# A change to a kernel

A Trainium2 kernel in Tile. Each change is traced through the code before it is run; then its result is given, and at the end why.

## The inputs

From the reference program:

~~~python
kernel_name = 'mk_decoder_preln_d1_seqx_r4_9d57a5'
~~~

The reference program's inputs, by name, type and shape:

~~~text
x: float32 [8, 256, 1024]
ctx_4096: float32 [8, 256, 1024]
L0_attn_Win: float32 [128, 1024]
L0_attn_bin: float32 [128]
L0_attn_ln1_w: float32 [4, 128]
L0_attn_ln1_b: float32 [4, 128]
L0_attn_phz_re: float32 [4, 128]
L0_attn_phz_im: float32 [4, 128]
L0_attn_lc_re: float32 [4, 128]
L0_attn_lc_im: float32 [4, 128]
L0_attn_sc_lin: float32 [4, 128]
L0_attn_ln2_w: float32 [4, 128]
L0_attn_ln2_b: float32 [4, 128]
L0_attn_W1: float32 [4, 512, 128]
L0_attn_b1: float32 [4, 512]
L0_attn_W2: float32 [4, 128, 512]
L0_attn_b2: float32 [4, 128]
L0_attn_lnl_w: float32 [128]
L0_attn_lnl_b: float32 [128]
L0_attn_Wout: float32 [1024, 128]
L0_attn_bout: float32 [1024]
L0_xattn_conv_w: float32 [1, 2, 7]
L0_xattn_bn_gamma: float32 [1]
L0_xattn_bn_beta: float32 [1]
L0_ffn_gate_w: float32 [1024, 8]
L0_ffn_expert_w: float32 [8, 1024, 1024]
~~~

## The kernel

This version passes the check below.

~~~python
from contextlib import ExitStack
import concourse.bass as bass
import concourse.tile as tile
from concourse import mybir
from concourse.masks import make_identity
from concourse._compat import with_exitstack
F32 = mybir.dt.float32
U8 = mybir.dt.uint8
I32 = mybir.dt.int32
AF = mybir.ActivationFunctionType
ALU = mybir.AluOpType
AX = mybir.AxisListType
P = 128
B, S, D = 8, 256, 1024
NT = B * S // P
DEPTH, DIM, DFF = 4, 128, 512
NK = D // P
NCH = 4
CT = 512
E = 8
EPS = 1e-5
TOPC = 154
DROP = S - TOPC
TILES = 5
CAP = TILES * P
META = 4
W = META + D
FAR = 1 << 20
SENT = -3.4028234663852886e38
TINY = 1e-30
TAPS = 7
PARTS = 4
GH = B * NK // PARTS
TRIALS = 5
SHARE = -0.2563
REACH = 0.6
SLOPE = 84.0
_COLS = {}
_at = 0
for _name, _n in (
    ("bin", 1), ("ln1_w", DEPTH), ("ln1_b", DEPTH), ("phz_re", DEPTH), ("phz_im", DEPTH),
    ("lc_re", DEPTH), ("lc_im", DEPTH), ("sc_lin", DEPTH), ("ln2_w", DEPTH), ("ln2_b", DEPTH),
    ("b1", DEPTH * 4), ("b2", DEPTH), ("lnl_w", 1), ("lnl_b", 1),
    ("conv_w", 2 * TAPS), ("bn_gamma", 1), ("bn_beta", 1),
):
    _COLS[_name] = (_at, _n)
    _at += _n
NVEC = _at
@with_exitstack
def decoder_kernel(ctx: ExitStack, tc: tile.TileContext, x, x_t, ctx_t, vecs, win_t, w1_t, w2_t, wout_t,
                   bout, gate_w, expert_w, out):
    nc = tc.nc
    const = ctx.enter_context(tc.tile_pool(name="const", bufs=1))
    until_routed = ctx.enter_context(ExitStack())
    xpool = until_routed.enter_context(tc.tile_pool(name="x", bufs=1, side="right"))
    maskp = ctx.enter_context(tc.tile_pool(name="mask", bufs=1))
    psum = ctx.enter_context(tc.tile_pool(name="psum", bufs=2, space=bass.MemoryType.PSUM))
    def ps_tp():
        return psum.tile([P, CT], F32, tag="tp", name="ps_tp", bufs=2)
    def ps_mm():
        return psum.tile([P, CT], F32, tag="mm", name="ps_mm", bufs=4)
    def ps_st():
        return psum.tile([P, CT], F32, tag="st", name="ps_st", bufs=2)
    ident = const.tile([P, P], F32, name="ident")
    make_identity(nc, ident)
    ones = const.tile([P, P], F32, name="ones")
    nc.gpsimd.memset(ones, 1.0)
    mean_w = const.tile([P, 1], F32, name="mean_w")
    nc.gpsimd.memset(mean_w, 1.0 / DIM)
    root = const.tile([P, NT // NCH], F32, name="minus_half")
    nc.gpsimd.memset(root, -0.5)
    center = const.tile([P, P], F32, name="center")
    nc.vector.tensor_scalar(center, ident, 1.0 / DIM, None, ALU.subtract)
    eps_t = const.tile([P, 1], F32, name="eps_t")
    nc.gpsimd.memset(eps_t, EPS)
    upper = const.tile([P, P], F32, name="upper")
    nc.gpsimd.memset(upper, 1.0)
    nc.gpsimd.affine_select(out=upper, in_=upper, pattern=[[1, P]], compare_op=ALU.is_gt, fill=0.0,
                            base=0, channel_multiplier=-1)
    def numbered(name, pattern, n, base=0, step=1):
        i = const.tile([P, n], I32, name=f"{name}_i")
        nc.gpsimd.iota(i, pattern=pattern, base=base, channel_multiplier=step)
        f = const.tile([P, n], F32, name=name)
        nc.gpsimd.tensor_copy(f, i)
        return f
    token = numbered("token", [[P, NT]], NT)
    myslot = numbered("myslot", [[P, E * TILES]], E * TILES)
    ebase = numbered("ebase", [[CAP, E]], E, step=0)
    spare = numbered("spare", [[1, 1]], 1, base=B * S)
    dram = ctx.enter_context(tc.tile_pool(name="dram", bufs=1, space=bass.MemoryType.DRAM))
    slots = dram.tile([E * CAP, W], F32, name="slots")
    normed_rows = dram.tile([B * S, D], F32, name="normed_rows")
    vec = const.tile([P, NVEC], F32, name="vec")
    nc.scalar.dma_start(out=vec, in_=vecs)
    gw = const.tile([P, NK, E], F32, name="gw")
    nc.scalar.dma_start(out=gw, in_=gate_w)
    bo = const.tile([P, D], F32, name="bo")
    nc.vector.memset(bo, 0.0)
    nc.scalar.dma_start(out=bo[0:1, :], in_=bout)
    def col(name, i=0):
        at, n = _COLS[name]
        return vec[:, at + i : at + i + 1]
    def cols(name):
        at, n = _COLS[name]
        return vec[:, at : at + n]
    xt = [xpool.tile([P, D], F32, tag=f"x{i}", name=f"x{i}") for i in range(NT)]
    zero = const.tile([P, W // 4], F32, name="zero")
    nc.gpsimd.memset(zero, 0.0)
    fills = []
    def after(ins, others, reason):
        for o in others:
            tc.add_manual_dep(ins, o.name, mybir.DependencyInfo(
                mybir.DependencyClass.Sync, mybir.DependencyReason.DATA), reason=reason)
    mask = maskp.tile([P, B, NK, S], U8, name="mask")
    def token_stats(pool, tiles):
        n = len(tiles)
        mv = pool.tile([P, n, 2], F32, tag="ts_mv", name="ts_mv", bufs=2)
        for q, t in enumerate(tiles):
            st = pool.tile([P, 2, 6], F32, tag="ts_st", name="ts_st", bufs=4)
            for g in range(2):
                nc.vector.bn_stats(st[:, g, :], t[:, g * CT : (g + 1) * CT])
            nc.vector.bn_aggr(mv[:, q, :], st)
        sd = pool.tile([P, n], F32, tag="ts_sd", name="ts_sd", bufs=2)
        nc.scalar.activation(sd, mv[:, :, 1], AF.Sqrt, bias=eps_t)
        rs = pool.tile([P, n], F32, tag="ts_rs", name="ts_rs", bufs=2)
        nc.vector.reciprocal(rs, sd)
        nm = pool.tile([P, n], F32, tag="ts_nm", name="ts_nm", bufs=2)
        nc.vector.scalar_tensor_tensor(nm, mv[:, :, 0], -1.0, rs, ALU.mult, ALU.mult)
        return rs, nm
    with ExitStack() as early:
        tkp = early.enter_context(tc.tile_pool(name="topk", bufs=1))
        with ExitStack() as dec:
            wp = dec.enter_context(tc.tile_pool(name="wdec", bufs=1))
            w1 = wp.tile([P, DEPTH, DFF], F32, name="w1")
            w2 = wp.tile([P, DEPTH, DFF // P, DIM], F32, name="w2")
            wo = wp.tile([P, D], F32, name="wo")
            b1 = wp.tile([P, DEPTH * 4], F32, name="b1f")
            shift = wp.tile([P, DEPTH + 1], F32, name="shift")
            def over_features(rb, rs):
                for q in range(4):
                    nc.tensor.transpose(rb[:, q * P : (q + 1) * P],
                                        rs[:, q : q + 1].to_broadcast([P, P]), ident)
            tabp = dec.enter_context(tc.tile_pool(name="tab", bufs=1))
            turn = tabp.tile([P, DEPTH, 2, S], F32, name="turn")
            turn_s = tabp.tile([P, DEPTH, 2, S], F32, name="turn_s")
            cosT, sinT = turn[:, :, 0, :], turn[:, :, 1, :]
            decay = tabp.tile([P, DEPTH], F32, name="decay")
            init_a = tabp.tile([P, DEPTH], F32, name="init_a")
            init_b = tabp.tile([P, DEPTH], F32, name="init_b")
            front = dec.enter_context(ExitStack())
            fp = front.enter_context(tc.tile_pool(name="front", bufs=2))
            win = fp.tile([P, NK, DIM], F32, name="win", bufs=1)
            nc.sync.dma_start(out=win, in_=win_t)
            xts = []
            for c in range(NCH):
                ts = []
                for g in range(2):
                    t = fp.tile([P, 4, CT], F32, tag="xT", name="xT", bufs=3)
                    nc.sync.dma_start(out=t, in_=x_t[c, :, 4 * g : 4 * g + 4, :])
                    ts.append(t)
                for i in range(4 * c, 4 * c + 4):
                    nc.scalar.dma_start(out=xt[i], in_=x[i * P : (i + 1) * P, :])
                xts.append(ts)
            nc.sync.dma_start(out=w1, in_=w1_t)
            nc.sync.dma_start(out=w2, in_=w2_t)
            nc.sync.dma_start(out=wo, in_=wout_t)
            with tc.tile_pool(name="tabtmp", bufs=1) as tt:
                def small(name):
                    return tt.tile([P, DEPTH], F32, tag=name, name=name)
                v = nc.vector
                pr, pi = cols("phz_re"), cols("phz_im")
                m0, m1, mg = small("m0"), small("m1"), small("mg")
                v.scalar_tensor_tensor(m0, pr, -1.0, pr, ALU.mult, ALU.max)
                v.scalar_tensor_tensor(m1, pi, -1.0, pi, ALU.mult, ALU.max)
                v.tensor_tensor(mg, m0, m1, ALU.max)
                some, none = small("some"), small("none")
                v.tensor_scalar(some, mg, TINY, None, ALU.is_ge)
                v.tensor_scalar(none, mg, TINY, None, ALU.is_lt)
                ms, inv = small("ms"), small("inv")
                v.tensor_scalar(ms, mg, TINY, None, ALU.max)
                v.reciprocal(inv, ms)
                v.tensor_tensor(inv, inv, some, ALU.mult)
                a, b = small("a"), small("b")
                v.tensor_tensor(a, pr, inv, ALU.mult)
                v.tensor_tensor(a, a, none, ALU.add)
                v.tensor_tensor(b, pi, inv, ALU.mult)
                n2, bb = small("n2"), small("bb")
                v.tensor_tensor(n2, a, a, ALU.mult)
                v.tensor_tensor(bb, b, b, ALU.mult)
                v.tensor_tensor(n2, n2, bb, ALU.add)
                n1, r0, r1 = small("n1"), small("r0"), small("r1")
                nc.scalar.activation(n1, n2, AF.Sqrt)
                v.reciprocal(r0, n1)
                v.tensor_tensor(r1, r0, r0, ALU.mult)
                v.tensor_tensor(r1, r1, n2, ALU.mult)
                v.tensor_scalar(r1, r1, -0.5, 1.5, ALU.mult, ALU.add)
                v.tensor_tensor(r1, r1, r0, ALU.mult)
                ur, ui = small("ur"), small("ui")
                v.tensor_tensor(ur, a, r1, ALU.mult)
                v.tensor_tensor(ui, b, r1, ALU.mult)
                mod = small("mod")
                v.tensor_tensor(mod, n2, r1, ALU.mult)
                v.tensor_tensor(mod, mod, mg, ALU.mult)
                nc.scalar.activation(decay, mod, AF.Tanh)
                lr, li, scl = cols("lc_re"), cols("lc_im"), cols("sc_lin")
                t0, t1 = small("t0"), small("t1")
                v.tensor_tensor(t0, lr, ur, ALU.mult)
                v.tensor_tensor(t1, li, ui, ALU.mult)
                v.tensor_tensor(t0, t0, t1, ALU.subtract)
                v.tensor_tensor(init_a, t0, scl, ALU.mult)
                t2, t3 = small("t2"), small("t3")
                v.tensor_tensor(t2, lr, ui, ALU.mult)
                v.tensor_tensor(t3, li, ur, ALU.mult)
                v.tensor_tensor(t2, t2, t3, ALU.add)
                v.scalar_tensor_tensor(init_b, t2, -1.0, scl, ALU.mult, ALU.mult)
                g = nc.gpsimd
                g.memset(cosT[:, :, 0:1], 1.0)
                g.memset(sinT[:, :, 0:1], 0.0)
                pc, ps = ur, ui
                n = 1
                while n < S:
                    lo, hi = slice(0, n), slice(n, 2 * n)
                    cb = pc.unsqueeze(2).to_broadcast([P, DEPTH, n])
                    sb = ps.unsqueeze(2).to_broadcast([P, DEPTH, n])
                    ta = tt.tile([P, DEPTH, S // 2], F32, tag="ta", name="ta", bufs=1)
                    tb = tt.tile([P, DEPTH, S // 2], F32, tag="tb", name="tb", bufs=1)
                    g.tensor_tensor(cosT[:, :, hi], cosT[:, :, lo], cb, ALU.mult)
                    g.tensor_tensor(ta[:, :, lo], sinT[:, :, lo], sb, ALU.mult)
                    g.tensor_tensor(cosT[:, :, hi], cosT[:, :, hi], ta[:, :, lo], ALU.subtract)
                    g.tensor_tensor(sinT[:, :, hi], sinT[:, :, lo], cb, ALU.mult)
                    g.tensor_tensor(tb[:, :, lo], cosT[:, :, lo], sb, ALU.mult)
                    g.tensor_tensor(sinT[:, :, hi], sinT[:, :, hi], tb[:, :, lo], ALU.add)
                    n *= 2
                    if n < S:
                        nc_, ns_ = small(f"pc{n}"), small(f"ps{n}")
                        q0 = small(f"pq{n}")
                        g.tensor_tensor(nc_, pc, pc, ALU.mult)
                        g.tensor_tensor(q0, ps, ps, ALU.mult)
                        g.tensor_tensor(nc_, nc_, q0, ALU.subtract)
                        g.tensor_tensor(ns_, pc, ps, ALU.mult)
                        g.tensor_tensor(ns_, ns_, ns_, ALU.add)
                        pc, ps = nc_, ns_
                for l in range(DEPTH):
                    g.tensor_scalar(turn_s[:, l], turn[:, l], col("sc_lin", l), None, ALU.mult)
            v = nc.vector
            off = fp.tile([P, NK], F32, name="off", bufs=1)
            v.tensor_reduce(off, win, AX.X, ALU.add)
            v.tensor_scalar(off, off, 1.0 / DIM, None, ALU.mult)
            v.tensor_tensor(win, win, off.unsqueeze(2).to_broadcast([P, NK, DIM]), ALU.subtract)
            om = ps_st()
            for k in range(NK):
                nc.tensor.matmul(out=om[:, 0:DIM], lhsT=ones, rhs=win[:, k, :], start=(k == 0),
                                 stop=(k == NK - 1))
            omm = fp.tile([P, DIM], F32, name="omm", bufs=1)
            v.tensor_scalar(omm, om[:, 0:DIM], 1.0 / D, None, ALU.mult)
            v.tensor_tensor(win, win, omm.unsqueeze(1).to_broadcast([P, NK, DIM]), ALU.subtract)
            bp = ps_st()
            nc.tensor.matmul(out=bp[:, 0:1], lhsT=center, rhs=col("bin"), start=True, stop=True)
            v.tensor_copy(shift[:, 0:1], bp[:, 0:1])
            h = []
            for c in range(NCH):
                mv = fp.tile([P, 4, 2], F32, tag="mv", name="mv")
                for q in range(4):
                    st = fp.tile([P, 2, 6], F32, tag="st", name="st", bufs=4)
                    for g in range(2):
                        v.bn_stats(st[:, g, :], xt[4 * c + q][:, g * CT : (g + 1) * CT])
                    v.bn_aggr(mv[:, q, :], st)
                ve = fp.tile([P, 4], F32, tag="ve0", name="ve0")
                v.tensor_scalar(ve, mv[:, :, 1], EPS, None, ALU.add)
                rs = fp.tile([P, 4], F32, tag="rs0", name="rs0")
                nc.gpsimd.tensor_tensor(rs, ve, root, ALU.pow)
                rb = ps_st()
                over_features(rb, rs)
                rbs = fp.tile([P, CT], F32, tag="rbs", name="rbs", bufs=1)
                nc.scalar.copy(rbs, rb)
                hps = ps_tp()
                for k in range(NK):
                    nc.tensor.matmul(out=hps, lhsT=win[:, k, :], rhs=xts[c][k // 4][:, k % 4, :],
                                     start=(k == 0), stop=(k == NK - 1))
                h0 = fp.tile([P, CT], F32, tag="h0", name="h0")
                v.tensor_tensor(h0, hps, rbs, ALU.mult)
                h.append(ps_mm())
                nc.tensor.matmul(out=h[c], lhsT=ident, rhs=h0, start=True, stop=True)
            t16 = fp.tile([P, 16], F32, name="t16", bufs=1)
            v.tensor_reduce(t16, w2.rearrange("p l k d -> p (l k) d"), AX.X, ALU.add)
            v.tensor_scalar(t16, t16, 1.0 / DIM, None, ALU.mult)
            for l in range(DEPTH):
                v.tensor_tensor(w2[:, l], w2[:, l], t16[:, 4 * l : 4 * l + 4].unsqueeze(2)
                                .to_broadcast([P, 4, DIM]), ALU.subtract)
            bp = ps_st()
            nc.tensor.matmul(out=bp[:, 0:DEPTH], lhsT=center, rhs=cols("b2"), start=True, stop=True)
            for l in range(DEPTH):
                v.tensor_tensor(shift[:, l + 1 : l + 2], shift[:, l : l + 1], bp[:, l : l + 1], ALU.add)
            bp = ps_st()
            for l in range(DEPTH):
                for f in range(4):
                    j = 4 * l + f
                    nc.tensor.matmul(out=bp[:, j : j + 1], lhsT=w1[:, l, f * P : (f + 1) * P],
                                     rhs=col("ln2_b", l), start=True, stop=True)
            v.tensor_tensor(b1, bp[:, 0 : 4 * DEPTH], cols("b1"), ALU.add)
            for l in range(DEPTH):
                v.tensor_scalar(w1[:, l], w1[:, l], col("ln2_w", l), None, ALU.mult)
            for g in range(2):
                o = slice(g * CT, (g + 1) * CT)
                bp = ps_st()
                nc.tensor.matmul(out=bp[0:1, :], lhsT=col("lnl_b"), rhs=wo[:, o], start=True,
                                 stop=True)
                v.tensor_tensor(bo[0:1, o], bo[0:1, o], bp[0:1, :], ALU.add)
                v.tensor_scalar(wo[:, o], wo[:, o], col("lnl_w"), None, ALU.mult)
            front.close()
            lp = dec.enter_context(tc.tile_pool(name="lay", bufs=2))
            def normed(c, l, tag):
                off = shift[:, l : l + 1]
                sq = lp.tile([P, CT], F32, tag="sq", name="sq")
                nc.scalar.activation(sq, h[c], AF.Square, bias=off)
                st = ps_st()
                for q in range(4):
                    nc.tensor.matmul(out=st[:, q : q + 1], lhsT=sq[:, q * P : (q + 1) * P], rhs=mean_w,
                                     start=True, stop=True)
                ve = lp.tile([P, 4], F32, tag="ve", name="ve", bufs=4)
                nc.vector.tensor_scalar(ve, st[:, 0:4], EPS, None, ALU.add)
                rs = lp.tile([P, 4], F32, tag="rs", name="rs", bufs=4)
                nc.gpsimd.tensor_tensor(rs, ve, root, ALU.pow)
                over_features(st, rs)
                rb = lp.tile([P, CT], F32, tag="rb", name="rb")
                nc.scalar.copy(rb, st)
                y = lp.tile([P, CT], F32, tag=tag, name=tag)
                nc.vector.scalar_tensor_tensor(y, h[c], off, rb, ALU.add, ALU.mult)
                return y
            def both(v, dims):
                return v.unsqueeze(dims).to_broadcast([P, 2, 2, S])
            for l in range(DEPTH):
                for c in range(NCH):
                    y = normed(c, l, "y")
                    s = lp.tile([P, 2, S], F32, tag="s", name="s")
                    nc.scalar.activation(s.rearrange("p a t -> p (a t)"), y, AF.Silu,
                                         bias=col("ln1_b", l), scale=col("ln1_w", l))
                    mi = lp.tile([P, 2, 2, S], F32, tag="mi", name="mi", bufs=2)
                    nc.vector.tensor_tensor(mi, both(s, 1), both(turn_s[:, l], 2), ALU.mult)
                    for a, ini in enumerate((init_a, init_b)):
                        for q in range(2):
                            nc.vector.tensor_tensor_scan(
                                mi[:, a, q, :], decay[:, l : l + 1].to_broadcast([P, S]),
                                mi[:, a, q, :], ini[:, l : l + 1], ALU.mult, ALU.add)
                    nc.vector.tensor_tensor(mi, mi, both(turn[:, l], 2), ALU.mult)
                    for a in range(2):
                        nc.tensor.matmul(out=h[c], lhsT=center,
                                         rhs=mi[:, a].rearrange("p q t -> p (q t)"),
                                         start=False, stop=(a == 1), skip_group_check=True)
                for c in range(NCH):
                    z = normed(c, l, "z")
                    fs = []
                    for f in range(DFF // P):
                        fps = ps_tp()
                        nc.tensor.matmul(out=fps, lhsT=w1[:, l, f * P : (f + 1) * P], rhs=z,
                                         start=True, stop=True)
                        ft = lp.tile([P, CT], F32, tag="f", name="f", bufs=5)
                        nc.scalar.activation(ft, fps, AF.Silu, bias=b1[:, 4 * l + f : 4 * l + f + 1])
                        fs.append(ft)
                    for f, ft in enumerate(fs):
                        nc.tensor.matmul(out=h[c], lhsT=w2[:, l, f, :], rhs=ft, start=False,
                                         stop=(f == DFF // P - 1), skip_group_check=True)
            for c in range(NCH):
                z = normed(c, DEPTH, "z")
                for q in range(4):
                    t = xt[4 * c + q]
                    for g in range(2):
                        o = slice(g * CT, (g + 1) * CT)
                        op = ps_tp()
                        nc.tensor.matmul(out=op, lhsT=z[:, q * P : (q + 1) * P], rhs=wo[:, o],
                                         start=True, stop=False)
                        nc.tensor.matmul(out=op, lhsT=ones, rhs=bo[:, o],
                                         start=False, stop=True)
                        nc.vector.tensor_tensor(t[:, o], t[:, o], op, ALU.add)
        v = nc.vector
        fails = tkp.tile([P, PARTS], F32, name="fails", bufs=1)
        place = tkp.tile([P, 8], F32, name="place", bufs=1)
        for r in range(8):
            nc.gpsimd.memset(place[:, r : r + 1], float(r + 1))
        power = tkp.tile([P, GH], F32, name="power", bufs=1)
        nc.gpsimd.memset(power, 0.5)
        def signs(n):
            return float(S - 2 * n)
        for hb in range(PARTS):
            ctx_h = tkp.tile([P, GH, S], F32, tag="ctx", name="ctx", bufs=2)
            for q in range(GH // 4):
                b, g = divmod(hb * (GH // 4) + q, 2)
                nc.sync.dma_start(out=ctx_h[:, 4 * q : 4 * q + 4, :].rearrange("p j c -> p (j c)"),
                                  in_=ctx_t[b, g])
            def small(name, n=1, dt=F32):
                shape = [P, GH] if n == 1 else [P, GH, n]
                return tkp.tile(shape, dt, tag=f"tk_{name}", name=f"tk_{name}", bufs=2)
            def pair(name, dt=F32):
                return tkp.tile([P, 2, GH], dt, tag=f"tk_{name}", name=f"tk_{name}", bufs=2)
            st = small("st", 6)
            for i in range(GH):
                v.bn_stats(st[:, i, :], ctx_h[:, i, :])
            sd = small("sd")
            v.tensor_scalar(sd, st[:, :, 2], 2.0 / S, TINY, ALU.mult, ALU.add)
            nc.gpsimd.tensor_tensor(sd, sd, power, ALU.pow)
            trial = pair("trial")
            ends = tkp.tile([P, 2, 2, GH], F32, tag="tk_ends", name="tk_ends", bufs=2)
            v.scalar_tensor_tensor(trial[:, 0], sd, -SHARE, st[:, :, 1], ALU.mult, ALU.subtract)
            v.scalar_tensor_tensor(ends[:, 0, 0], sd, REACH, trial[:, 0], ALU.mult, ALU.add)
            v.scalar_tensor_tensor(ends[:, 0, 1], sd, -REACH, trial[:, 0], ALU.mult, ALU.add)
            nc.gpsimd.memset(ends[:, 1, 0], signs(DROP - REACH * SLOPE))
            nc.gpsimd.memset(ends[:, 1, 1], signs(DROP + REACH * SLOPE))
            for n in range(TRIALS - 1):
                for i in range(GH):
                    junk = tkp.tile([P, S], F32, tag="tkj", name="tkj")
                    nc.scalar.activation(junk, ctx_h[:, i, :], AF.Sign, bias=trial[:, 0, i : i + 1],
                                         accum_out=trial[:, 1, i : i + 1])
                is_low, is_high = small("is_low", dt=U8), small("is_high", dt=U8)
                v.tensor_scalar(is_low, trial[:, 1], signs(DROP), None, ALU.is_gt)
                v.tensor_scalar(is_high, trial[:, 1], signs(DROP), None, ALU.is_le)
                for side, which in enumerate((is_low, is_high)):
                    v.copy_predicated(ends[:, :, side], which.unsqueeze(1).to_broadcast([P, 2, GH]),
                                      trial)
                aim = DROP + (3.5 if n == TRIALS - 2 else 2.5)
                wide, r, w = pair("wide"), small("r"), small("w")
                v.tensor_tensor(wide, ends[:, :, 1], ends[:, :, 0], ALU.subtract)
                v.reciprocal(r, wide[:, 1])
                v.scalar_tensor_tensor(w, ends[:, 1, 0], signs(aim), r, ALU.subtract, ALU.mult)
                v.scalar_tensor_tensor(w, w, -1.0, wide[:, 0], ALU.max, ALU.mult)
                trial = pair("trial")
                v.tensor_tensor(trial[:, 0], ends[:, 0, 0], w, ALU.subtract)
            t, up, m8 = small("t"), small("up"), small("m8", 8)
            v.tensor_scalar(t, trial[:, 0], -1.0, None, ALU.mult)
            for i in range(GH):
                hid = tkp.tile([P, S], F32, tag="hid", name="hid")
                v.tensor_scalar(hid, ctx_h[:, i, :], t[:, i : i + 1], 0.0, ALU.is_ge, ALU.add,
                                accum_out=up[:, i : i + 1])
                v.scalar_tensor_tensor(hid, hid, SENT, ctx_h[:, i, :], ALU.mult, ALU.add)
                v.max(m8[:, i, :], hid)
            k, kept, after_, same = small("k"), small("kept"), small("after"), small("same")
            v.tensor_scalar(k, up, -1.0, float(TOPC), ALU.mult, ALU.add)
            oh, prod = small("oh", 8), small("prod", 8)
            v.tensor_tensor(oh, place.unsqueeze(1).to_broadcast([P, GH, 8]),
                            k.unsqueeze(2).to_broadcast([P, GH, 8]), ALU.is_equal)
            v.tensor_tensor(prod, oh, m8, ALU.mult)
            v.tensor_reduce(kept, prod, AX.X, ALU.add)
            next_ = small("next", 7)
            v.tensor_tensor(next_, oh[:, :, 0:7], m8[:, :, 1:8], ALU.mult)
            v.tensor_reduce(after_, next_, AX.X, ALU.add)
            v.tensor_tensor(same, after_, kept, ALU.is_equal)
            v.scalar_tensor_tensor(same, k, 0.5, same, ALU.is_gt, ALU.mult)
            v.scalar_tensor_tensor(t, k, 0.0, t, ALU.is_equal, ALU.mult)
            v.tensor_tensor(t, t, kept, ALU.add)
            v.scalar_tensor_tensor(same, k, 7.5, same, ALU.is_gt, ALU.max)
            v.scalar_tensor_tensor(same, k, -0.5, same, ALU.is_lt, ALU.max)
            v.tensor_reduce(fails[:, hb : hb + 1], same, AX.X, ALU.max)
            for i in range(GH):
                b, j = divmod(hb * GH + i, NK)
                v.tensor_scalar(mask[:, b, j, :], ctx_h[:, i, :], t[:, i : i + 1], None, ALU.is_ge)
        fills.extend(
            nc.sync.dma_start(out=slots[i * P : (i + 1) * P, :].rearrange("p (a w) -> p a w", a=4),
                              in_=zero.unsqueeze(1).to_broadcast([P, 4, W // 4])).ins
            for i in range(E * TILES))
        bad = tkp.tile([P, 1], F32, name="bad", bufs=1)
        v.tensor_reduce(bad, fails, AX.X, ALU.max)
        bp = ps_st()
        nc.tensor.matmul(out=bp[0:1, 0:1], lhsT=bad, rhs=ones[:, 0:1], start=True, stop=True)
        any_ = tkp.tile([1, 1], I32, name="any", bufs=1)
        v.tensor_copy(any_, bp[0:1, 0:1])
        wrong = nc.values_load(any_[0:1, 0:1], min_val=0, max_val=P)
    with tc.If(wrong != 0):
        with tc.tile_pool(name="slow", bufs=2) as tkp:
            for b in range(B):
                for g in range(2):
                    raw = tkp.tile([P, 4, S], F32, tag="raw", name="raw", bufs=1)
                    nc.sync.dma_start(out=raw.rearrange("p j c -> p (j c)"), in_=ctx_t[b, g])
                    t = tkp.tile([P, 4, S], F32, tag="tk", name="tk")
                    nc.scalar.mul(t, raw[:, :, ::-1], -1.0)
                    for j in range(4):
                        w = t[:, j, :]
                        left = DROP
                        while left > 0:
                            m8 = tkp.tile([P, 8], F32, tag="m8", name="m8", bufs=4)
                            nc.vector.max(m8, w)
                            if left < 8:
                                nc.vector.memset(m8[:, left:8], SENT)
                            nc.vector.match_replace(w, m8, w, SENT)
                            left -= 8
                    nc.vector.tensor_scalar(mask[:, b, 4 * g : 4 * g + 4, :], t[:, :, ::-1], SENT,
                                            None, ALU.is_gt)
    rows = until_routed.enter_context(tc.tile_pool(name="rows", bufs=1, side="right"))
    pay = rows.tile([P, NT, W], F32, name="pay")
    ep = ctx.enter_context(tc.tile_pool(name="route", bufs=2))
    with tc.tile_pool(name="xattn", bufs=2) as cp:
        NC = B * NK
        smax = cp.tile([P, 2, B, NK], F32, name="smax", bufs=1)
        ssum = cp.tile([P, 2, B, NK], F32, name="ssum", bufs=1)
        xns = []
        for c in range(NCH):
            tiles = xt[4 * c : 4 * c + 4]
            rs, nm = token_stats(cp, tiles)
            for q, t in enumerate(tiles):
                xn = pay[:, 4 * c + q, META:W]
                nc.scalar.activation(xn, t, AF.Identity, bias=nm[:, q : q + 1],
                                     scale=rs[:, q : q + 1])
                xns.append(xn)
            for b in (2 * c, 2 * c + 1):
                for j in range(0, NK, 2):
                    tp = ps_tp()
                    for jj in range(2):
                        for u in range(2):
                            nc.tensor.transpose(
                                tp[:, jj * S + u * P : jj * S + (u + 1) * P],
                                xns[2 * b + u][:, (j + jj) * P : (j + jj + 1) * P], ident)
                    comb = cp.tile([P, 2, 2, S], F32, tag="comb", name="comb")
                    tv = tp.rearrange("p (j c) -> p j c", j=2)
                    nc.vector.tensor_tensor(comb[:, 0], tv, mask[:, b, j : j + 2, :], ALU.mult)
                    nc.vector.tensor_tensor(comb[:, 1], tv, comb[:, 0], ALU.subtract)
                    nc.vector.tensor_reduce(smax[:, :, b, j : j + 2], comb, AX.X, ALU.max)
                    for st in range(2):
                        for jj in range(2):
                            junk = cp.tile([P, S], F32, tag="junk", name="junk")
                            nc.scalar.activation(
                                junk, comb[:, st, jj, :], AF.Copy,
                                accum_out=ssum[:, st, b, j + jj : j + jj + 1])
        for st, n in ((0, TOPC), (1, DROP)):
            nc.vector.tensor_scalar(ssum[:, st], ssum[:, st], 1.0 / S, S / n, ALU.mult, ALU.mult)
        sh = []
        for base, edge in ((1, 0), (-1, 7)):
            m = cp.tile([P, P], F32, tag=f"sh{edge}", name=f"sh{edge}", bufs=1)
            nc.gpsimd.memset(m, 0.0)
            if base == 1:
                nc.gpsimd.tensor_copy(m[:, 1:P], ident[:, 0 : P - 1])
            else:
                nc.gpsimd.tensor_copy(m[:, 0 : P - 1], ident[:, 1:P])
            nc.gpsimd.memset(m.rearrange("p (g e) -> p g e", e=NK)[:, :, edge : edge + 1], 0.0)
            sh.append(m)
        HALO = TAPS // 2
        rows = []
        for src in (smax, ssum):
            tp = ps_tp()
            nc.tensor.transpose(tp[:, 0:P], src.rearrange("p s b j -> p (s b j)"), ident)
            r = cp.tile([P, P + 2 * HALO], F32, tag="row", name="row")
            nc.vector.tensor_copy(r[:, HALO : HALO + P], tp[:, 0:P])
            hl = ps_st()
            nc.tensor.matmul(out=hl[:, 0:HALO], lhsT=sh[0], rhs=r[:, P : P + HALO],
                             start=True, stop=True)
            nc.vector.tensor_copy(r[:, 0:HALO], hl[:, 0:HALO])
            hr = ps_st()
            nc.tensor.matmul(out=hr[:, 0:HALO], lhsT=sh[1], rhs=r[:, HALO : 2 * HALO],
                             start=True, stop=True)
            nc.vector.tensor_copy(r[:, HALO + P :], hr[:, 0:HALO])
            rows.append(r)
        z = cp.tile([P, P], F32, name="zc", bufs=1)
        for ch in range(2):
            for k in range(TAPS):
                w = col("conv_w", ch * TAPS + k)
                if ch == 0 and k == 0:
                    nc.vector.tensor_scalar(z, rows[0][:, 0:P], w, None, ALU.mult)
                else:
                    nc.vector.scalar_tensor_tensor(z, rows[ch][:, k : k + P], w, z, ALU.mult, ALU.add)
        half = cp.tile([P, P], F32, name="half", bufs=1)
        nc.gpsimd.memset(half, 0.0)
        for st in range(2):
            r = slice(st * NC, (st + 1) * NC)
            nc.gpsimd.memset(half[r, r], 1.0 / (B * D))
        def stream_mean(src):
            one = cp.tile([P, 1], F32, tag="one", name="one")
            nc.vector.tensor_reduce(one, src, AX.X, ALU.add)
            mp = ps_st()
            nc.tensor.matmul(out=mp[:, 0:1], lhsT=half, rhs=one, start=True, stop=True)
            got = cp.tile([P, 1], F32, tag="got", name="got")
            nc.vector.tensor_copy(got, mp[:, 0:1])
            return got
        nc.vector.tensor_scalar(z, z, stream_mean(z), None, ALU.subtract)
        zq = cp.tile([P, P], F32, name="zq", bufs=1)
        nc.vector.tensor_tensor(zq, z, z, ALU.mult)
        sd = cp.tile([P, 1], F32, name="bn_sd", bufs=1)
        nc.scalar.activation(sd, stream_mean(zq), AF.Sqrt, bias=eps_t)
        rsd = cp.tile([P, 1], F32, name="bn_rs", bufs=1)
        nc.vector.reciprocal(rsd, sd)
        nc.vector.tensor_scalar(z, z, rsd, col("bn_gamma"), ALU.mult, ALU.mult)
        nc.vector.tensor_scalar(z, z, col("bn_beta"), 0.0, ALU.add, ALU.max)
        ga = cp.tile([P, P], F32, name="ga", bufs=1)
        nc.scalar.activation(ga, z, AF.Sigmoid)
        tp = ps_tp()
        nc.tensor.transpose(tp[:, 0:P], ga, ident)
        gT = cp.tile([P, 2, B, NK], F32, name="gT", bufs=1)
        nc.vector.tensor_copy(gT.rearrange("p s b j -> p (s b j)"), tp[:, 0:P])
        gd = cp.tile([P, B, NK], F32, name="gd", bufs=1)
        nc.vector.tensor_tensor(gd, gT[:, 0], gT[:, 1], ALU.subtract)
        lg = ep.tile([P, NT, 2 * E], F32, name="lg", bufs=1)
        nc.gpsimd.memset(lg, SENT)
        nc.vector.tensor_copy(pay[:, :, 3], token)
        wover = ep.tile([P, NT, E], F32, name="wover", bufs=1)
        count = ep.tile([P, E], F32, name="count", bufs=1)
        TC = NT // NCH
        def grid(name, bufs=2):
            return ep.tile([P, TC, E], F32, tag=name, name=name, bufs=bufs)
        def over_experts(v):
            return v.unsqueeze(2).to_broadcast([P, TC, E])
        scatters = []
        def route(c, before):
            tiles = xt[TC * c : TC * c + TC]
            rs, nm = token_stats(ep, tiles)
            for q, t in enumerate(tiles):
                i = TC * c + q
                nc.scalar.dma_start(out=out[i * P : (i + 1) * P, :], in_=t)
                xn = pay[:, i, META:W]
                nc.scalar.activation(xn, t, AF.Identity, bias=nm[:, q : q + 1], scale=rs[:, q : q + 1])
                nc.sync.dma_start(out=normed_rows[i * P : (i + 1) * P, :], in_=xn)
                xT = ep.tile([P, D], F32, tag="xTr", name="xTr")
                for g in range(2):
                    tp = ps_mm()
                    for k in range(4):
                        kk = 4 * g + k
                        nc.tensor.transpose(tp[:, k * P : (k + 1) * P],
                                            xn[:, kk * P : (kk + 1) * P], ident)
                    if g == 0:
                        nc.scalar.copy(xT[:, 0:CT], tp)
                    else:
                        nc.vector.tensor_copy(xT[:, CT:D], tp)
                lp_ = ps_st()
                for k in range(NK):
                    nc.tensor.matmul(out=lp_[:, 0:E], lhsT=xT[:, k * P : (k + 1) * P],
                                     rhs=gw[:, k, :], start=(k == 0), stop=(k == NK - 1))
                nc.vector.tensor_copy(lg[:, i, 0:E], lp_[:, 0:E])
            at_c = slice(TC * c, TC * c + TC)
            m8 = ep.tile([P, TC, 8], F32, tag="top8", name="top8")
            left = ep.tile([P, TC, 2 * E], F32, tag="leftover", name="leftover")
            df, wt, sel = grid("df"), grid("wt"), grid("sel")
            for q in range(TC):
                nc.vector.max(m8[:, q, :], lg[:, TC * c + q, 0:E])
            nc.vector.tensor_tensor(df, lg[:, at_c, 0:E], m8[:, :, 0:1].to_broadcast([P, TC, E]),
                                    ALU.subtract)
            nc.scalar.activation(df, df, AF.Exp)
            nc.vector.memset(m8[:, :, 2:8], SENT)
            for q in range(TC):
                nc.vector.match_replace(left[:, q, :], m8[:, q, :], lg[:, TC * c + q, :], SENT)
            nc.vector.tensor_scalar(sel, left[:, :, 0:E], SENT, None, ALU.is_le)
            nc.vector.tensor_tensor(wt, sel, df, ALU.mult)
            tot = ep.tile([P, TC], F32, tag="tot", name="tot")
            nc.vector.tensor_reduce(tot, wt, AX.X, ALU.add)
            nc.vector.reciprocal(tot, tot)
            nc.vector.tensor_tensor(wt, wt, over_experts(tot), ALU.mult)
            rank = ps_st()
            for q in range(TC):
                o = slice(q * E, (q + 1) * E)
                first = before is None
                nc.tensor.matmul(out=rank[:, o], lhsT=upper, rhs=sel[:, q, :], start=True, stop=first)
                if not first:
                    nc.tensor.matmul(out=rank[:, o], lhsT=ones, rhs=before, start=False, stop=True)
                upto = ep.tile([P, E], F32, tag="upto", name="upto", bufs=6)
                if first:
                    nc.vector.tensor_copy(upto, sel[:, q, :])
                else:
                    nc.vector.tensor_tensor(upto, before, sel[:, q, :], ALU.add)
                before = upto
            rank = rank[:, 0 : TC * E].rearrange("p (q e) -> p q e", q=TC)
            over, slot, key = grid("over"), grid("slot"), grid("key")
            nc.vector.tensor_scalar(over, rank, float(CAP), None, ALU.is_ge)
            nc.vector.tensor_tensor(wover[:, at_c, :], wt, over, ALU.mult)
            by_e = ebase.unsqueeze(1).to_broadcast([P, TC, E])
            nc.vector.tensor_tensor(slot, rank, by_e, ALU.add)
            nc.vector.scalar_tensor_tensor(slot, over, float(FAR), slot, ALU.mult, ALU.add)
            nc.vector.tensor_scalar(key, sel, -float(FAR), float(FAR), ALU.mult, ALU.add)
            nc.vector.tensor_tensor(key, key, by_e, ALU.add)
            low = ep.tile([P, TC], F32, tag="low", name="low")
            nc.vector.tensor_reduce(low, key, AX.X, ALU.min)
            isa, isb = grid("isa"), grid("isb")
            nc.vector.tensor_tensor(isa, key, over_experts(low), ALU.is_equal)
            nc.vector.tensor_tensor(isb, sel, isa, ALU.subtract)
            places = []
            for m, (which, what) in enumerate(((isa, slot), (isb, slot), (isa, wt), (isb, wt))):
                prod = grid("prod")
                nc.vector.tensor_tensor(prod, which, what, ALU.mult)
                got = ep.tile([P, TC], F32, tag=f"got{m}", name=f"got{m}")
                nc.vector.tensor_reduce(got, prod, AX.X, ALU.add)
                nc.vector.tensor_copy(pay[:, at_c, (2, None, 0, 1)[m]], got) if m != 1 else None
                if m < 2:
                    at = ep.tile([P, TC], I32, tag=f"at{m}", name=f"at{m}", bufs=NCH)
                    nc.vector.tensor_copy(at, got)
                    places.append(at)
            for q in range(TC):
                for at in places:
                    move = nc.gpsimd.indirect_dma_start(
                        out=slots, out_offset=bass.IndirectOffsetOnAxis(ap=at[:, q : q + 1], axis=0),
                        in_=pay[:, TC * c + q, :], in_offset=None, bounds_check=E * CAP - 1,
                        oob_is_err=False).ins
                    for other in scatters:
                        tc.declare_no_dep(move, other, reason="distinct rows")
                    after(move, fills, "zeroes first")
                    scatters.append(move)
            return before
        before = None
        for b in range(B):
            for g in range(2):
                gate = cp.tile([P, 4, S], F32, tag="gate", name="gate")
                for j in range(4):
                    jj = 4 * g + j
                    nc.vector.tensor_scalar(gate[:, j, :], mask[:, b, jj, :], gd[:, b, jj : jj + 1],
                                            gT[:, 1, b, jj : jj + 1], ALU.mult, ALU.add)
                for u in range(2):
                    i = 2 * b + u
                    o = slice(g * CT, (g + 1) * CT)
                    tp = ps_tp()
                    for j in range(4):
                        nc.tensor.transpose(tp[:, j * P : (j + 1) * P],
                                            gate[:, j, u * P : (u + 1) * P], ident)
                    gx = cp.tile([P, CT], F32, tag="gx", name="gx")
                    nc.vector.tensor_tensor(gx, xns[i][:, o], tp, ALU.mult)
                    nc.gpsimd.tensor_tensor(xt[i][:, o], xt[i][:, o], gx, ALU.add)
            if b % 2:
                before = route(b // 2, before)
        total = ps_st()
        nc.tensor.matmul(out=total[:, 0:E], lhsT=ones, rhs=before, start=True, stop=True)
        nc.vector.tensor_copy(count, total[:, 0:E])
    until_routed.close()
    wpool = ctx.enter_context(tc.tile_pool(name="wexp", bufs=5))
    KH = NK // 2
    sp_ = ctx.enter_context(tc.tile_pool(name="slots", bufs=2))
    def load_weights(e):
        ws = []
        for g in range(2):
            for kh in range(2):
                w = wpool.tile([P, KH, CT], F32, tag="w", name="w")
                nc.sync.dma_start(
                    out=w,
                    in_=expert_w[e, kh * KH * P : (kh + 1) * KH * P, g * CT : (g + 1) * CT].rearrange(
                        "(k p) o -> p k o", p=P))
                ws.append(w)
        return ws
    def transposed(src):
        xT = sp_.tile([P, D], F32, tag="xT", name="xT", bufs=3)
        for g in range(2):
            tp = ps_tp()
            for k in range(4):
                kk = 4 * g + k
                nc.tensor.transpose(tp[:, k * P : (k + 1) * P], src[:, kk * P : (kk + 1) * P], ident)
            if g == 0:
                nc.scalar.copy(xT[:, 0:CT], tp)
            else:
                nc.vector.tensor_copy(xT[:, CT:D], tp)
        return xT
    def through(ws, xT, g):
        op = ps_mm()
        for k in range(NK):
            nc.tensor.matmul(out=op, lhsT=xT[:, k * P : (k + 1) * P],
                             rhs=ws[2 * g + k // KH][:, k % KH, :], start=(k == 0),
                             stop=(k == NK - 1))
        return op
    for e in range(E):
        ws = load_weights(e)
        sl = sp_.tile([P, TILES, W], F32, tag="sl", name="sl")
        fetch = nc.sync.dma_start(out=sl, in_=slots[e * CAP : (e + 1) * CAP, :].rearrange(
            "(t p) w -> p t w", p=P)).ins
        after(fetch, scatters, "rows in slots")
        def small(name, dt=F32):
            return sp_.tile([P, TILES], dt, tag=name, name=name)
        here = myslot[:, e * TILES : (e + 1) * TILES]
        first, wgt, used, to = small("first"), small("wgt"), small("used"), small("to", I32)
        nc.vector.tensor_tensor(first, sl[:, :, 2], here, ALU.is_equal)
        nc.vector.tensor_tensor(wgt, sl[:, :, 0], sl[:, :, 1], ALU.subtract)
        nc.vector.tensor_tensor(wgt, wgt, first, ALU.mult)
        nc.vector.tensor_tensor(wgt, wgt, sl[:, :, 1], ALU.add)
        nc.vector.tensor_scalar(used, myslot[:, 0:TILES], count[:, e : e + 1], None, ALU.is_lt)
        nc.vector.tensor_scalar(first, sl[:, :, 3], spare, None, ALU.subtract)
        nc.vector.tensor_tensor(first, first, used, ALU.mult)
        nc.vector.tensor_scalar(to, first, spare, None, ALU.add)
        for t in range(TILES):
            xT = transposed(sl[:, t, META:W])
            y = sp_.tile([P, D], F32, tag="y", name="y", bufs=3)
            for g in range(2):
                op = through(ws, xT, g)
                o = slice(g * CT, (g + 1) * CT)
                if g == 0:
                    nc.scalar.mul(y[:, o], op, wgt[:, t : t + 1])
                else:
                    nc.vector.tensor_scalar(y[:, o], op, wgt[:, t : t + 1], None, ALU.mult)
            nc.gpsimd.indirect_dma_start(
                out=out, out_offset=bass.IndirectOffsetOnAxis(ap=to[:, t : t + 1], axis=0),
                in_=y, in_offset=None, bounds_check=B * S + P - 1, compute_op=ALU.add)
    most = ep.tile([P, 1], F32, name="most", bufs=1)
    nc.vector.tensor_reduce(most, count, AX.X, ALU.max)
    nc.vector.tensor_scalar(most, most, float(CAP), None, ALU.is_gt)
    some = ep.tile([P, 1], I32, name="some_over", bufs=1)
    nc.vector.tensor_copy(some, most)
    full = nc.values_load(some[0:1, 0:1], min_val=0, max_val=1)
    with tc.If(full != 0):
        with tc.For_i(0, E) as e:
            ws = []
            for g in range(2):
                for kh in range(2):
                    w = wpool.tile([P, KH, CT], F32, tag="w", name="w")
                    nc.sync.dma_start(
                        out=w,
                        in_=expert_w[bass.ds(e, 1), kh * KH * P : (kh + 1) * KH * P,
                                     g * CT : (g + 1) * CT].rearrange("a (k p) o -> p (a k) o", p=P))
                    ws.append(w)
            we = sp_.tile([P, NT], F32, tag="we", name="we")
            nc.vector.tensor_copy(we, wover[:, :, bass.ds(e, 1)].rearrange("p i a -> p (i a)"))
            for i in range(NT):
                xn = sp_.tile([P, D], F32, tag="xn", name="xn")
                nc.sync.dma_start(out=xn, in_=normed_rows[i * P : (i + 1) * P, :])
                xT = transposed(xn)
                y = sp_.tile([P, D], F32, tag="y", name="y", bufs=3)
                nc.scalar.dma_start(out=y, in_=out[i * P : (i + 1) * P, :])
                for g in range(2):
                    op = through(ws, xT, g)
                    o = slice(g * CT, (g + 1) * CT)
                    nc.vector.scalar_tensor_tensor(y[:, o], op, we[:, i : i + 1], y[:, o],
                                                   ALU.mult, ALU.add)
                nc.scalar.dma_start(out=out[i * P : (i + 1) * P, :], in_=y)
def _laid_out(i):
    import numpy as np
    i = {k: np.asarray(v) for k, v in i.items()}
    a = {k[len("L0_attn_"):]: v for k, v in i.items() if k.startswith("L0_attn_")}
    vec = np.empty((P, NVEC), np.float32)
    def put(name, value):
        at, n = _COLS[name]
        vec[:, at : at + n] = value
    for name in ("ln1_w", "ln1_b", "phz_re", "phz_im", "lc_re", "lc_im", "sc_lin", "ln2_w", "ln2_b",
                 "b2"):
        put(name, a[name].T)
    for name in ("bin", "lnl_w", "lnl_b"):
        put(name, a[name][:, None])
    put("b1", a["b1"].reshape(DEPTH * 4, P).T)
    put("conv_w", i["L0_xattn_conv_w"].reshape(1, -1))
    put("bn_gamma", i["L0_xattn_bn_gamma"].reshape(1, 1))
    put("bn_beta", i["L0_xattn_bn_beta"].reshape(1, 1))
    ctx_t = i["ctx_4096"].reshape(B, S, 2, 4, P).transpose(0, 2, 4, 3, 1)
    return {
        "x": i["x"].reshape(B * S, D),
        "x_t": i["x"].reshape(NCH, CT, NK, P).transpose(0, 3, 2, 1),
        "ctx_t": ctx_t.reshape(B, 2, P, 4 * S),
        "vecs": vec,
        "win_t": a["Win"].T.reshape(NK, P, DIM).transpose(1, 0, 2),
        "w1_t": a["W1"].transpose(2, 0, 1),
        "w2_t": a["W2"].reshape(DEPTH, DIM, DFF // P, P).transpose(3, 0, 2, 1),
        "wout_t": a["Wout"].T,
        "bout": a["bout"].reshape(1, D),
        "gate_w": i["L0_ffn_gate_w"].reshape(NK, P, E).transpose(1, 0, 2),
        "expert_w": i["L0_ffn_expert_w"],
    }
def kernel(**inputs):
    import numpy as _np
    import concourse.bacc as _bacc
    import concourse.tile as _tile
    from concourse import mybir as _mybir
    from concourse.bass_utils import run_bass_kernel_spmd as _run
    nc = _bacc.Bacc("TRN2", target_bir_lowering=False, num_devices=1)
    arrays, args = {}, []
    for name, a in _laid_out(inputs).items():
        a = _np.ascontiguousarray(a)
        arrays[f"in_{name}_dram"] = a
        args.append(nc.dram_tensor(f"in_{name}_dram", a.shape, _mybir.dt.from_np(a.dtype), kind="ExternalInput").ap())
    args.append(nc.dram_tensor("out_0_dram", (B * S + P, D), F32, kind="ExternalOutput").ap())
    with _tile.TileContext(nc) as tc:
        decoder_kernel(tc, *args)
    r = _run(nc, [arrays], core_ids=[0])
    return r.results[0]["out_0_dram"][: B * S].reshape(B, S, D)
~~~

## The check

Each version is built for the chip and then run in the instruction-level simulator with its race detector on. The run must end, and the outputs must be finite and agree with the reference within bounds. A version can fail by a data race, a semaphore race, a deadlock, NaN or inf, wrong values, a read of memory that it has not written, or a refusal by the build. The simulator fills memory that was never written with NaN and refuses most reads of bytes that still belong to an earlier tile. Tile gives a tile its slot at its first write; tiles of one tag take their slots in the order in which the code first writes them, while other ready work may be reordered; a deadlock over slots is found when the kernel is built.

## Change 1, to the kernel above

~~~diff
--- before.py
+++ after.py
@@ -104,9 +104,6 @@
         at, n = _COLS[name]
         return vec[:, at : at + n]
     xt = [xpool.tile([P, D], F32, tag=f"x{i}", name=f"x{i}") for i in range(NT)]
-    zero = const.tile([P, W // 4], F32, name="zero")
-    nc.gpsimd.memset(zero, 0.0)
-    fills = []
     def after(ins, others, reason):
         for o in others:
             tc.add_manual_dep(ins, o.name, mybir.DependencyInfo(
@@ -164,7 +161,7 @@
             nc.sync.dma_start(out=w1, in_=w1_t)
             nc.sync.dma_start(out=w2, in_=w2_t)
             nc.sync.dma_start(out=wo, in_=wout_t)
-            with tc.tile_pool(name="tabtmp", bufs=1) as tt:
+            with tc.high_priority(), tc.tile_pool(name="tabtmp", bufs=1) as tt:
                 def small(name):
                     return tt.tile([P, DEPTH], F32, tag=name, name=name)
                 v = nc.vector
@@ -452,10 +449,6 @@
             for i in range(GH):
                 b, j = divmod(hb * GH + i, NK)
                 v.tensor_scalar(mask[:, b, j, :], ctx_h[:, i, :], t[:, i : i + 1], None, ALU.is_ge)
-        fills.extend(
-            nc.sync.dma_start(out=slots[i * P : (i + 1) * P, :].rearrange("p (a w) -> p a w", a=4),
-                              in_=zero.unsqueeze(1).to_broadcast([P, 4, W // 4])).ins
-            for i in range(E * TILES))
         bad = tkp.tile([P, 1], F32, name="bad", bufs=1)
         v.tensor_reduce(bad, fails, AX.X, ALU.max)
         bp = ps_st()
@@ -684,7 +677,6 @@
                         oob_is_err=False).ins
                     for other in scatters:
                         tc.declare_no_dep(move, other, reason="distinct rows")
-                    after(move, fills, "zeroes first")
                     scatters.append(move)
             return before
         before = None
@@ -753,15 +745,16 @@
         def small(name, dt=F32):
             return sp_.tile([P, TILES], dt, tag=name, name=name)
         here = myslot[:, e * TILES : (e + 1) * TILES]
-        first, wgt, used, to = small("first"), small("wgt"), small("used"), small("to", I32)
+        first, wgt, used = small("first"), small("wgt"), small("used", U8)
+        to, token_of = small("to", I32), small("token_of", I32)
         nc.vector.tensor_tensor(first, sl[:, :, 2], here, ALU.is_equal)
         nc.vector.tensor_tensor(wgt, sl[:, :, 0], sl[:, :, 1], ALU.subtract)
         nc.vector.tensor_tensor(wgt, wgt, first, ALU.mult)
         nc.vector.tensor_tensor(wgt, wgt, sl[:, :, 1], ALU.add)
         nc.vector.tensor_scalar(used, myslot[:, 0:TILES], count[:, e : e + 1], None, ALU.is_lt)
-        nc.vector.tensor_scalar(first, sl[:, :, 3], spare, None, ALU.subtract)
-        nc.vector.tensor_tensor(first, first, used, ALU.mult)
-        nc.vector.tensor_scalar(to, first, spare, None, ALU.add)
+        nc.vector.tensor_copy(to, spare.to_broadcast([P, TILES]))
+        nc.vector.tensor_copy(token_of, sl[:, :, 3])
+        nc.vector.copy_predicated(to, used, token_of)
         for t in range(TILES):
             xT = transposed(sl[:, t, META:W])
             y = sp_.tile([P, D], F32, tag="y", name="y", bufs=3)
~~~

### Trace

1. Hunks in order.
 - Hunk 1 drops the const tile `zero` ([P, 257] F32), its memset and the list `fills`.
 - Hunk 2 wraps the `tabtmp` block in `tc.high_priority()`. It touches the `small` tags, `ta`, `tb`, `turn`, `turn_s`, `decay`, `init_a` and `init_b`.
 - Hunk 3 drops the 40 DMAs that zeroed the DRAM tile `slots` ([5120, 1028] F32).
 - Hunk 4 drops `after(move, fills, "zeroes first")` from each scatter.
 - Hunk 5 makes `used` U8, adds the I32 tag `token_of`, and builds `to` by a copy and a `copy_predicated`.

2. Names. `zero` was read only by the fill DMAs and `fills` only by the `after` call. All three uses are gone, so no dangling name remains. `after` still serves `after(fetch, scatters, "rows in slots")`. Space shrinks in `const` by the tile's 1028 bytes per partition, padded up to a multiple of 32, and grows by two small `token_of` slots in `slots`. No space question arises.

3. Hunk 2. Could the raised priority make a cycle over slots? The block reads `vec`, loaded by `nc.scalar.dma_start(out=vec, in_=vecs)` before it, and its own tiles. It needs no `win`, `xts` or PSUM. `ta` and `tb` have one slot each. The first trip has n = 1 (columns 0 and 1), a middle trip n = 16, the last n = 128 (columns 128 to 255). Each trip rewrites `ta` after the subtract of the previous trip, and nothing outside the block holds them. `small(f"pc{n}")` has a fresh tag per n. No wait leads from the block to later work, so no cycle closes. The numbers are unaltered. The definition of `high_priority` is not printed.

4. Hunk 4. Does a scatter lose an order it needs? The dependency kept the zeroes from overwriting payloads. With the fills gone there is no other earlier writer of `slots`. Scatters write distinct rows, since a slot is expert base plus rank. `fetch` still depends on every scatter. No race comes from the removal.

5. Hunk 3. Who writes the rows of `slots` now? Only `nc.gpsimd.indirect_dma_start(out=slots, ...)`. There are 2048 tokens with two experts each, so at most 4096 rows are written. The tile has 8 × 640 = 5120 rows. At least 1024 rows stay unwritten, whatever the routing. An expert with the average count of 512 has its whole block t = 4 (slots 512 to 639) unwritten.

6. Who reads them? `fetch = nc.sync.dma_start(out=sl, in_=slots[e * CAP : (e + 1) * CAP, :]...)` copies all 640 rows of each expert, used or not. Over e = 0 to 7 that is every row of `slots`. Never-written memory holds NaN in the simulator, so `sl` receives at least 1024 rows of NaN: columns 0 to 3 and the 1024 payload values. This holds on every schedule.

7. Are those NaN kept from the index? `used` is `myslot[:, 0:TILES] < count[e]`. `myslot` is p + 128t for t = 0 to 4, so with count 512 the blocks t = 0 to 3 are used and t = 4 is not. If count exceeds 640, all are used and all were written, as ranks below CAP are all taken. `to` starts as `spare` = 2048 + p. `token_of` is the I32 conversion of column 3, where NaN becomes some integer. `copy_predicated(to, used, token_of)` takes only used entries. `used` is U8, as are the masks of the earlier `copy_predicated`, and `to` and `token_of` are both I32. Every index stays within `B * S + P - 1`, so no access is out of bounds. The old form, NaN times 0, would have failed here; the new form masks it.

8. Is the NaN masked in the other consumers? `first` compares `sl[:, :, 2]` with `here`, which gives 0 for NaN. Next, `wgt = sl[:, :, 0] - sl[:, :, 1]` is NaN; times `first` it remains NaN; plus `sl[:, :, 1]` it remains NaN. No predicate covers `wgt`. So Vector instructions read NaN operands and write NaN for every unused slot, from the first expert with an unused slot onward.

9. The payload. `transposed(sl[:, t, META:W])` sends all 128 rows of a block through `nc.tensor.transpose(..., ident)`. The Trainium skill's TensorE page describes a transpose as a matmul in transpose mode with the identity as the other operand, `out = in.T @ identity`. In a mixed block, for example count 500 and t = 3, rows 116 to 127 are NaN and rows 0 to 115 are real. If the product is formed arithmetically, column i of `src` gives sum over p of src[p, i]·ident[p, j], and NaN × 0 at p = 116 makes every j NaN. Real tokens would be spoiled and scattered into rows of `out` below 2048. If transpose mode moves values through unchanged, NaN stays in its own token columns. The skill says 2-byte transposes overwrite pairs, but does not state how a NaN in fp32 passes. This point stays open.

10. If the transpose is clean, does the rest confine the NaN? In `through`, output row j uses only xT[:, j], so NaN stays in row j. `y` row j is NaN, and `to[j, t]` is 2048 + j, so the accumulate lands in spare rows that the host slices off with `[: B * S]`. The returned rows would be finite and right. Even so, NaN exists on the way in `sl`, `wgt`, `xT`, PSUM and `y`, and in the spare rows of the output tensor `out_0_dram`.

11. Remaining place: the overflow branch reads `normed_rows`, `wover` and `count`, all written for all tokens. It is untouched by the NaN unless step 9 spoils `out`.

12. Weighing. The high priority, the index path and the dependencies close. What does not close is the read of at least 1024 never-written rows. The predicate protects only `to`; `wgt` and the payload carry NaN into Vector and Tensor instructions on every schedule. The read of unwritten DRAM and the NaN are one fault, and since such memory appears as NaN, it is expected to surface as NaN in a consumer of `sl` or, through the identity product, in the output. A pass would require that the simulator accept those reads, tolerate NaN in intermediates and move NaN through the transpose without spreading. The forecast is NaN.

Verdict before the run: it produces NaN or inf (chance of passing: 33 in 100).

### Result

The version produced NaN or inf.

~~~text
NonfiniteError: slots_103 has 231300 nan elements, 35.15625%
~~~

## Why change 1 failed

Another version passed the same check. Against the failing version (the hunks that bear on the fault; one other is left out):

~~~diff
--- before.py
+++ after.py
@@ -104,6 +104,7 @@
         at, n = _COLS[name]
         return vec[:, at : at + n]
     xt = [xpool.tile([P, D], F32, tag=f"x{i}", name=f"x{i}") for i in range(NT)]
+    fills = []
     def after(ins, others, reason):
         for o in others:
             tc.add_manual_dep(ins, o.name, mybir.DependencyInfo(
@@ -324,6 +325,8 @@
                 y = lp.tile([P, CT], F32, tag=tag, name=tag)
                 nc.vector.scalar_tensor_tensor(y, h[c], off, rb, ALU.add, ALU.mult)
                 return y
+            zero = lp.tile([P, W], F32, name="zero", bufs=1)
+            nc.gpsimd.memset(zero, 0.0)
             def both(v, dims):
                 return v.unsqueeze(dims).to_broadcast([P, 2, 2, S])
             for l in range(DEPTH):
@@ -341,9 +344,13 @@
                                 mi[:, a, q, :], ini[:, l : l + 1], ALU.mult, ALU.add)
                     nc.vector.tensor_tensor(mi, mi, both(turn[:, l], 2), ALU.mult)
                     for a in range(2):
-                        nc.tensor.matmul(out=h[c], lhsT=center,
-                                         rhs=mi[:, a].rearrange("p q t -> p (q t)"),
-                                         start=False, stop=(a == 1), skip_group_check=True)
+                        turned = nc.tensor.matmul(
+                            out=h[c], lhsT=center, rhs=mi[:, a].rearrange("p q t -> p (q t)"),
+                            start=False, stop=(a == 1), skip_group_check=True).ins
+                for i in range(l * E * TILES // DEPTH, (l + 1) * E * TILES // DEPTH):
+                    fill = nc.sync.dma_start(out=slots[i * P : (i + 1) * P, :], in_=zero).ins
+                    after(fill, [turned], "not at the start")
+                    fills.append(fill)
                 for c in range(NCH):
                     z = normed(c, l, "z")
                     fs = []
@@ -677,6 +684,7 @@
                         oob_is_err=False).ins
                     for other in scatters:
                         tc.declare_no_dep(move, other, reason="distinct rows")
+                    after(move, fills, "zeroes first")
                     scatters.append(move)
             return before
         before = None
~~~

The message counts 231300 NaN elements as 35.15625%, so the whole operand has 657920 elements. That is 640 × 1028, exactly the source of one `fetch`, `slots[e * CAP : (e + 1) * CAP, :]`. The NaN fill 231300 / 1028 = 225 whole rows, so scatters had written 415 rows of that expert.

The change removed the fill DMAs, leaving the scatters as the only writers of `slots`. At most 2048 × 2 = 4096 of 5120 rows are then written, yet the fetches read all of them. `copy_predicated(to, used, token_of)` masks only the index, after the read. The name `slots_103` and the size identify the source of a fetch, the only reader of `slots`; which expert it was is not given. The deciding rule is the check's: unwritten memory is NaN, and the message reports NaN in the data read.

In the repair, `fills`, the `zero` tile and ten fills per layer (40 × 128 = 5120 rows) write every row. `after(move, fills, "zeroes first")` puts them before the scatters, and the fetch already waits for the scatters. This is a cure. The kernel before the change was protected by the same order.

Chip harm is unclear (not run): finite leftovers would reach only spare rows, but leftover NaN could spoil real tokens if the transpose multiplies by `ident`.

The trace in hindsight. The forecast was right. Steps 5 and 6 decided it: fewer rows are written than the fetches read, on every schedule. One expectation in step 12 is false: "expected to surface as NaN in a consumer of `sl`". The message names `slots_103`, with 657920 elements, so it is the fetch's own source. The run stopped at that read, so the NaN in `sl`, `wgt` and the payload that steps 6 and 8 to 10 describe, and that step 12 expects in Vector and Tensor instructions "on every schedule", was never reached. The 225 rows fit the "at least 1024" over all eight experts. Step 3 rests on `high_priority`, which is not printed; step 7's "NaN becomes some integer" is a guess. The result does not settle step 9: no run shows whether NaN spreads through the transpose. The passing version lacks that possible second fault, because its unused rows are zero.

To carry over. When a change removes the zero fill of a DRAM buffer that scatters fill only in part, compare the rows written with the rows each later DMA reads; a predicate on the index comes after that read and protects neither the weights nor the payload.
